# A change to a kernel

A Trainium2 kernel in raw Bass. Each change is traced through the code before it is run; then its result is given, and at the end why.

## The inputs

From the reference program:

~~~python
kernel_name = 'mk_recurrent_d2_jaxref_r4_040c70'
~~~

The reference program's inputs, by name, type and shape:

~~~text
L0_attn_x: float32 [1, 2048, 512]
L0_attn_Wk: float32 [512, 512]
L0_attn_Wv: float32 [512, 512]
L0_attn_Wr: float32 [512, 512]
L0_attn_Wo: float32 [512, 512]
L0_attn_tm_k: float32 [1, 1, 512]
L0_attn_tm_v: float32 [1, 1, 512]
L0_attn_tm_r: float32 [1, 1, 512]
L0_attn_time_decay: float32 [512]
L0_attn_time_first: float32 [512]
L0_attn_ln_g: float32 [512]
L0_attn_ln_b: float32 [512]
L0_ffn_gate_w: float32 [2, 512]
L0_ffn_w_gate: float32 [2, 2048, 512]
L0_ffn_w_up: float32 [2, 2048, 512]
L0_ffn_w_down: float32 [2, 512, 2048]
L1_attn_Wq_sem: float32 [512, 512]
L1_attn_Wk_sem: float32 [512, 128]
L1_attn_Wq_geo: float32 [512, 512]
L1_attn_Wk_geo: float32 [512, 128]
L1_attn_Wv: float32 [512, 256]
L1_attn_Wo: float32 [1024, 512]
L1_attn_logit_scale: float32 [16]
L1_ffn_shared_w1: float32 [2, 512, 352]
L1_ffn_shared_b1: float32 [2, 352]
L1_ffn_shared_w2: float32 [2, 352, 512]
L1_ffn_shared_b2: float32 [2, 512]
L1_ffn_routed_w1: float32 [16, 512, 352]
L1_ffn_routed_b1: float32 [16, 352]
L1_ffn_routed_w2: float32 [16, 352, 512]
L1_ffn_routed_b2: float32 [16, 512]
L1_ffn_centroids: float32 [16, 512]
L1_ffn_bias: float32 [16]
~~~

## The kernel

This version passes the check below. Parts that the changes do not touch are left out, as marked.

~~~python
from contextlib import ExitStack
import concourse.bass as bass
from concourse import mybir
F32 = mybir.dt.float32
F32R = mybir.dt.float32r
ALU = mybir.AluOpType
ACT = mybir.ActivationFunctionType
AX = mybir.AxisListType
P = 128
D = 512
KC = D // P
T = 2048
NT = T // P
TB = 4
BLK = T // TB
TPB = BLK // P
WCOLS = 3072
H, HKV, DV = 16, 4, 64
MBLK, NPOOL, WIN = 64, 28, 256
HI, LO = 0, 1
PASSES = [(HI, HI), (HI, LO), (LO, HI)]
def f32(ap):
    return ap.bitcast(F32)
class Pools:
    def __init__(self, nc, ctx, tag):
        self.nc, self.ctx, self.tag, self.sems = nc, ctx, tag, []
        ctx.callback(self.give_back)
    def sb(self, name, shape, dt=F32):
        return self.ctx.enter_context(self.nc.sbuf_tensor(f"{self.tag}_{name}", shape, dt))
    def ps(self, name, shape, dt=F32):
        return self.ctx.enter_context(self.nc.psum_tensor(f"{self.tag}_ps_{name}", shape, dt))
    def sem(self, name):
        self.sems.append(self.nc.alloc_semaphore(f"{self.tag}_{name}"))
        return self.sems[-1]
    def give_back(self):
        self.nc.clear_and_free_semaphores(self.sems)
        self.nc.all_engine_barrier()
class Chain:
    def __init__(self, eng, sem, base=0):
        self.eng, self.sem, self.n = eng, sem, base
# ... lines 41 to 44 left out
def shared_experts_stage(nc, A, router, keep, xnT_dram, rows_dram, base_dram):
    FC, G = 3, 2
    HID = FC * P
    DOWN = KC * HID
    with ExitStack() as ctx:
        a = Pools(nc, ctx, "shared")
        raw = keep.pre[:, 0:WCOLS]
        w = [[a.sb(f"w{j}{'hl'[s]}", [P, WCOLS], F32R) for s in (HI, LO)] for j in range(G)]
        h = [[a.sb(f"h{j}{'hl'[s]}", [P, FC, BLK], F32R) for s in (HI, LO)] for j in range(2)]
# ... lines 54 to 88 stand in the diff
            sp.wait_ge(s_w, 2)
            sp.dma_start(keep.pre[:, 0:KC * KVW], A["att_kv"].rearrange("p c n -> p (c n)")).then_inc(s_ahead, 16)
# ... lines 91 to 96 left out
        def _(pool):
            for k in range(G * TB):
# ... lines 99 to 102 left out
                if k == 1:
                    pool.wait_ge(s_whi, 2)
                    nc.gpsimd.tensor_tensor(w[1][LO][:], raw, f32(w[1][HI][:]), ALU.subtract).then_inc(s_w, 1)
# ... lines 106 to 120 stand in the diff
                        act.wait_ge(s_h, (k - 1) * FC + f + 1)
                    nc.scalar.activation(h32[f][:], hb[f][:], ACT.Relu, bias=b1[:, f, g:g + 1]).then_inc(s_h32, 1)
# ... lines 123 to 126 left out
                    nc.scalar.copy(h[k % 2][HI][:, f, :], h32[f][:]).then_inc(s_hhi, 1)
                if k == 1:
# ... lines 129 to 137 stand in the diff
                    dve.wait_ge(s_rows, 16)
                for tt in range(TPB):
                    tile = k % TB * TPB + tt
                    dve.wait_ge(s_y, k * TPB + tt + 1)
                    nc.vector.tensor_tensor(y[:, tile, :], yb[tt][:], y[:, tile, :], ALU.add).then_inc(s_yadd, 1)
        @block.tensor
# ... lines 144 to 150 stand in the diff
                    for c in range(KC):
                        col = c * HID + f * P
                        for n, (p, q) in enumerate(PASSES):
                            last = nc.tensor.matmul(hb[f][:], w[g][p][:, col:col + P],
                                                    xn[q][:, TPB * tb:TPB * tb + TPB, c, :],
                                                    start=(c == 0 and n == 0), stop=(c == KC - 1 and n == 2))
                    last.then_inc(s_hid, 1)
            def down(k):
# ... lines 159 to 164 stand in the diff
                        pe.wait_ge(s_yadd, (k - 1) * TPB + tt + 1)
                    for f in range(FC):
                        for n, (p, q) in enumerate(PASSES):
                            last = nc.tensor.matmul(yb[tt][:], h[k % 2][p][:, f, tt * P:(tt + 1) * P],
# ... lines 169 to 180 stand in the diff
                hidden(k)
                env.tensor_step(pe, k)
# ... lines 183 to 186 left out
def logits_tensor(nc, pe, moving, wt, s_wt, yb, lgT, s_lgT, ident, E, ps, s_lg, s_parts=None):
    pe.wait_ge(s_wt, 1)
    for b in range(TB):
        if s_parts:
            pe.wait_ge(s_parts[b], 32)
        for c in range(KC):
            for n, (p, q) in enumerate(PASSES):
                last = nc.tensor.matmul(yb[b][0:E, :], wt[p][:, c, :], moving(q, c, b),
                                        start=(c == 0 and n == 0), stop=(c == KC - 1 and n == 2))
        last.then_inc(s_lg, 1)
    pe.wait_ge(s_lgT, TB)
    for t in range(NT):
        last = nc.tensor.transpose(ps[:, t, :], lgT[t // TPB][:, t % TPB * P:(t % TPB + 1) * P], ident[0:E, 0:E])
    last.then_inc(s_lg, 1)
RT = NT + 1
RP = NT // 2
RU = RP + 1
RBLOCKS = (4, 2, 1, 1)
RB = len(RBLOCKS) + 1
RG = 16
RW = KC * 2 * P + D
def front_stage(nc, A, keep, xT_dram, xs_dram):
    E = 2
    with ExitStack() as ctx:
        a = Pools(nc, ctx, "front")
        ident = a.sb("ident", [P, P])
# ... lines 213 to 226 left out
        lg = a.sb("logits", [P, NT])
# ... lines 228 to 236 left out
        table = a.sb("table", [P, 2 * RB])
        cases = a.sb("cases", [P, RP + 1])
        choice = a.sb("choice", [P, 2 * RB - 2, RP + 1])
        banks = [a.ps(f"xT{i}", [P, KC, P]) for i in range(4)]
# ... lines 241 to 249 left out
        s_dot = a.sem("logits_summed")
# ... lines 251 to 254 left out
        s_std = a.sem("std_ready")
# ... lines 256 to 270 left out
        def tiles(b):
            return slice(TPB * b, TPB * b + TPB)
        @block.sync
        def _(sp):
# ... lines 275 to 277 left out
            sp.dma_start(ident[:], A["ident"]).then_inc(s_id, 16)
# ... lines 279 to 300 left out
        def _(dve):
# ... lines 302 to 316 left out
            def scale(b):
                dve.wait_ge(s_std, b + 1)
# ... lines 319 to 324 left out
            def logits(first, last):
                for t in range(first, last):
                    dve.wait_ge(s_xn, t + 1)
                    if t >= 2:
                        dve.wait_ge(s_dot, t - 1)
                    nc.vector.scalar_tensor_tensor(terms[t % 2][:], y[:, t, :], 1.0, gd[:], ALU.mult, ALU.mult,
                                                   accum_out=lg[:, t:t + 1]).then_inc(s_dot, 1)
# ... lines 332 to 340 left out
            def places(b):
# ... lines 342 to 344 left out
                nc.vector.tensor_copy(keep.place[:, tiles(b)], keep.spot[:, tiles(b)]).then_inc(s_pos, 1)
# ... lines 346 to 425 left out
        def _(pe):
            def turn(t):
                pe.wait_ge(s_xn, t + 1)
                if t >= 4:
                    pe.wait_ge(s_wh, t - 3)
                for c in range(KC):
                    last = nc.tensor.transpose(banks[t % 4][:, c, :], y[:, t, c * P:(c + 1) * P], ident[:])
                last.then_inc(s_tr, 1)
# ... lines 434 to 457 left out
def routed_ffn_stage(nc, w_dram, xs_dram, ys_dram, ident_dram, keep, xT_dram):
    GU = 2 * P
    DOWN = KC * GU
# ... lines 461 to 466 left out
    START = [sum(ITEMS[:u]) for u in range(NI)]
    ITEM_BLOCK = [BLOCK_OF[t // 2] for t in START]
    def tiles(n):
# ... lines 470 to 472 left out
    with ExitStack() as ctx:
# ... lines 474 to 476 left out
        xs = [a.sb(f"xs{'hl'[s]}", [P, KC, RT * P], F32R) for s in (HI, LO)]
        y = keep.rows
        ident = a.sb("ident", [P, P])
        raw = [a.sb(f"raw{i}", [P, RW]) for i in range(2)]
        w = [[a.sb(f"w{b}{'hl'[s]}", [P, RW], F32R) for s in (HI, LO)] for b in range(RB)]
# ... lines 482 to 484 left out
        hT = [[a.sb(f"hT{i}{'hl'[s]}", [P, QR], F32R) for s in (HI, LO)] for i in range(2)]
        gb = [a.ps(f"gate{i}", [P, QR]) for i in range(2)]
        ub = [a.ps(f"up{i}", [P, QR]) for i in range(2)]
        yb = [a.ps(f"y{i}", [P, D]) for i in range(2)]
        hp = a.ps("h32", [P, QR])
        turned = a.ps("x", [P, KC, P])
# ... lines 491 to 496 left out
        s_raw = [a.sem(f"raw_loaded{i}") for i in range(2)]
        s_whi = a.sem("w_hi_ready")
        s_w = a.sem("w_ready")
# ... lines 500 to 600 left out
        def _(act):
# ... lines 602 to 616 left out
            def body(i, first, last):
                def step(k, n, j, u, start, entering):
# ... lines 619 to 629 left out
                    if not isinstance(k, int) or k >= 2:
                        act.wait_ge(s_y, 2 * RT * i + tiles(n - 1))
# ... lines 632 to 639 left out
        def _(dve):
# ... lines 641 to 645 left out
            def first_low(m):
                dve.wait_ge(s_whi, m + 1)
                nc.vector.tensor_tensor(w[m][LO][:], raw[m % 2][:], f32(w[m][HI][:]), ALU.subtract).then_inc(s_w, 1)
# ... lines 649 to 659 left out
            def add(i, n, parts, fresh):
                for tt in parts:
                    g, t = tiles(n) + tt, START[n % NI] + tt
                    dve.wait_ge(s_y, 2 * RT * i + g + 1)
                    if fresh:
                        nc.vector.tensor_copy(y[:, t, :], yb[g % 2][:]).then_inc(s_yadd, 1)
                    else:
                        nc.vector.tensor_tensor(y[:, t, :], yb[g % 2][:], y[:, t, :], ALU.add).then_inc(s_yadd, 1)
# ... lines 668 to 705 left out
        def _(pe):
# ... lines 707 to 716 left out
            def half(n, u, bank, side, steps, sem=True):
                wu, cols = w[ITEM_BLOCK[u]], ITEMS[u] * P
                rows = slice(START[u] * P, START[u] * P + cols)
# ... lines 720 to 734 left out
            def down(i, k, n, parts):
# ... lines 736 to 738 left out
                for tt in parts:
                    g = tiles(n) + tt
                    if not isinstance(i, int) or 2 * RT * i + g >= 2:
                        pe.wait_ge(s_yadd, 2 * RT * i + g - 1)
# ... lines 743 to 746 left out
            def body(i, first, last):
                def step(k, n, j, u, start, entering):
# ... lines 749 to 755 left out
                    if START[u] // 2 in FIRST_OF:
                        pe.wait_ge(s_w, 2 * RB * i + RB * j + ITEM_BLOCK[u] + 1)
# ... lines 758 to 769 left out
                    else:
# ... lines 771 to 773 left out
                        nc.tensor.transpose(turned[:, 0, :], single[:], ident[:]).then_inc(s_T, 1)
# ... lines 775 to 780 left out
def time_mix_stage(nc, A, keep, xT_dram, ys_dram, x1_dram, rows_dram, xnT_dram):
# ... lines 782 to 784 left out
    STEPS = KC * TB
    with ExitStack() as ctx:
# ... lines 787 to 794 stand in the diff
        e2v = [a.sb(f"e2v{i}", [P, BLK]) for i in range(2)]
# ... lines 796 to 802 stand in the diff
        x_in = [a.sb(f"x_in{i}", [P, D]) for i in range(2)]
        y = [a.sb(f"y{i}", [P, D]) for i in range(2)]
        part = [[a.sb(f"part{i}{'hl'[s]}", [P, KC, P], F32R) for s in (HI, LO)] for i in range(2)]
# ... lines 806 to 814 left out
        ident = a.sb("ident", [P, P])
        eps = a.sb("eps", [P, 1])
        one = a.sb("one", [P, 1])
# ... lines 818 to 825 stand in the diff
        s_set = a.sem("constants_set")
# ... lines 827 to 833 left out
        s_k = a.sem("k_summed")
        s_v = a.sem("v_summed")
        s_r = a.sem("r_summed")
# ... lines 837 to 856 left out
        s_std = a.sem("std_ready")
# ... lines 858 to 879 left out
        s_bs = a.sem("block_sums")
# ... lines 881 to 890 stand in the diff
        def walk(step):
            for s in range(STEPS):
                step(s, s // KC, s % KC)
        @block.sync
        def _(sp):
# ... lines 896 to 907 left out
            def store_parts(j):
                sp.wait_ge(s_lo, j + 1)
                for s in (HI, LO):
                    sp.dma_start(xnT_dram[s, j, :, :], f32(part[j % 2][s][:]).rearrange("p c n -> p (c n)"))\
                      .then_inc(s_ps[j % 2], 16)
            sp.dma_start(vec[:], A["mix_vec"]).then_inc(s_vec, 16)
            for m in range(4):
                sp.dma_start(w[m][:], A["mix_w"][m, :, :, :]).then_inc(s_w[m], 16)
# ... lines 916 to 921 stand in the diff
                    if 1 <= b + 1 < TB:
# ... lines 923 to 943 left out
            for s_m in (s_mk, s_mv, s_mr):
# ... lines 945 to 950 stand in the diff
            store_x1(9)
            load_rows(11)
# ... lines 953 to 958 stand in the diff
                store_rows(j)
# ... lines 960 to 967 left out
                    store_parts(j - 2)
# ... lines 969 to 980 stand in the diff
            def diff(b):
                need(pool, s_x, 16 * b)
                need(pool, s_mr, KC * b)
                for h in range(2):
                    cs = slice(2 * h, 2 * h + 2)
# ... lines 986 to 1000 left out
            def gate(b, halves=(0, 1)):
                for h in halves:
                    cs = slice(2 * h, 2 * h + 2)
# ... lines 1004 to 1007 left out
            def gather(j):
# ... lines 1009 to 1011 left out
                nc.gpsimd.indirect_dma_start(
                    out=g[t][:], out_offset=None, in_=ys_dram,
                    in_offset=bass.IndirectOffsetOnAxis(ap=keep.pos[:, j:j + 1], axis=0)).then_inc(s_g[t], 16)
# ... lines 1015 to 1052 left out
        def _(dve):
# ... lines 1054 to 1061 left out
            def blend(m, b):
                sem, done = ((s_mk, s_k), (s_mv, s_v), (s_mr, s_r))[m]
# ... lines 1064 to 1069 left out
            def peak(s):
# ... lines 1071 to 1076 left out
                dve.wait_ge(s_k, s + 1)
# ... lines 1078 to 1082 left out
                nc.vector.tensor_tensor(E[s % 2][:, 3, :], kp[s % 2][:], pp[:, 0:BLK], ALU.subtract).then_inc(s_beta, 1)
            def sums(s):
# ... lines 1085 to 1094 left out
                dve.wait_ge(s_v, s + 1)
                nc.vector.tensor_tensor(f2v[:], vp[s % 2][:], e[:, 1, :], ALU.mult).then_inc(s_f2v, 1)
                nc.vector.tensor_tensor(e2v[s % 2][:], vp[s % 2][:], e[:, 3, :], ALU.mult).then_inc(s_e2v, 1)
# ... lines 1098 to 1109 left out
            def centre(b):
                dve.wait_ge(s_mean, b + 1)
                for h in range(2):
                    cs = slice(2 * h, 2 * h + 2)
                    nc.vector.tensor_tensor(wkv[b % 2][:, cs], wkv[b % 2][:, cs],
                                            mq[:].unsqueeze(1).to_broadcast([P, 2, BLK]), ALU.subtract).then_inc(s_ctr, 1)
            def norm(b):
                dve.wait_ge(s_std, b + 1)
                nc.vector.reciprocal(rstd[:], rstd[:]).then_inc(s_rs, 1)
                dve.wait_ge(s_rs, b + 1)
                for h in range(2):
                    cs = slice(2 * h, 2 * h + 2)
# ... lines 1122 to 1136 left out
            def invert(k):
                pair = slice(k % 2 * 2, k % 2 * 2 + 2)
                dve.wait_ge(s_sd, k + 1)
                nc.vector.reciprocal(istd[:, pair], istd[:, pair]).then_inc(s_is, 1)
            def row_norm(j):
# ... lines 1142 to 1144 left out
                need(dve, s_ys[j % 2], 16 * (j // 2))
                nc.vector.tensor_scalar(y[j % 2][:], g[t][:], mv[:, t, 0:1], istd[:, t:t + 1],
# ... lines 1147 to 1153 stand in the diff
                  .then_inc(s_lo, 1)
            blend(K_, 0)
# ... lines 1156 to 1162 left out
            def step(s, b, c):
                q = b - 2
                if s < STEPS:
# ... lines 1166 to 1198 left out
                if 0 <= s - 1 < STEPS:
# ... lines 1200 to 1209 left out
                        row_norm(TPB * q + 2)
                if 0 <= s - 2 < STEPS:
# ... lines 1212 to 1218 stand in the diff
            gate_out(8)
            gate_out(9)
# ... lines 1221 to 1261 left out
        def _(act):
# ... lines 1263 to 1279 left out
            def gates(b, pair):
                for c in (2 * pair, 2 * pair + 1):
                    act.wait_ge(s_r, KC * b + c + 1)
# ... lines 1283 to 1287 left out
            def squares(b):
                for h in range(2):
                    cs = slice(2 * h, 2 * h + 2)
                    act.wait_ge(s_ctr, 2 * b + h + 1)
                    need(act, s_var, b)
                    nc.scalar.activation(sq[:, cs], wkv[b % 2][:, cs], ACT.Square).then_inc(s_sq, 1)
            def std(b):
                act.wait_ge(s_var, b + 1)
                need(act, s_nrm, 2 * b)
                nc.scalar.activation(rstd[:], mq[:], ACT.Sqrt, bias=eps[:]).then_inc(s_std, 1)
# ... lines 1298 to 1302 left out
            def silu(j):
                t = j % TPB
                act.wait_ge(s_g[t], 16 * (j // TPB + 1))
                nc.scalar.activation(g[t][:], g[t][:], ACT.Silu, scale=keep.top[:, j:j + 1]).then_inc(s_si, 1)
            def row_std(k):
                pair = slice(k % 2 * 2, k % 2 * 2 + 2)
                act.wait_ge(s_ag, 2 * k + 2)
                need(act, s_y, 2 * k - 2)
                nc.scalar.activation(istd[:, pair], mv[:, pair, 1], ACT.Sqrt, bias=eps[:]).then_inc(s_sd, 1)
# ... lines 1312 to 1318 stand in the diff
                if c >= 2 and 0 <= q < TB:
                    high(TPB * q + c - 2)
                elif c < 2 and 0 <= q - 1 < TB:
                    high(TPB * (q - 1) + c + 2)
                if s < STEPS:
# ... lines 1324 to 1360 left out
        def _(pe):
            pe.wait_ge(s_set, 5)
            def project(bank, m, c, sem):
# ... lines 1364 to 1372 left out
            def key(s):
                b, c = s // KC, s % KC
                if s == 0:
                    pe.wait_ge(s_w[K_], 16)
# ... lines 1377 to 1380 left out
            def value(s):
                b, c = s // KC, s % KC
                if s == 0:
                    pe.wait_ge(s_w[V_], 16)
# ... lines 1385 to 1388 left out
            def gates(b, pair):
                if b == 0 and pair == 0:
                    pe.wait_ge(s_w[R_], 16)
# ... lines 1392 to 1402 left out
            def variance(b):
                pe.wait_ge(s_ctr, 2 * b + 2)
                average(sq, s_var, lambda k: pe.wait_ge(s_sq, 2 * b + k // 2 + 1))
            def output(j):
                b, t = j // TPB, j % TPB
                if j == 0:
                    pe.wait_ge(s_w[O_], 16)
# ... lines 1410 to 1426 left out
            def turn(j):
                if j == 0:
# ... lines 1429 to 1438 stand in the diff
            def step(s, b, c):
                q = b - 2
# ... lines 1441 to 1447 left out
                if s + 2 < STEPS:
                    key(s + 2)
                if c == 0 and 0 <= q - 1 < TB:
                    turn(TPB * (q - 1) + 3)
                if s + 1 < STEPS:
                    value(s + 1)
                if c >= 1 and 0 <= q < TB:
                    turn(TPB * q + c - 1)
# ... lines 1456 to 1464 left out
            turn(7)
            mean(TB - 1)
# ... lines 1467 to 1472 stand in the diff
            output(13)
            turn(10)
# ... lines 1475 to 1489 stand in the diff
        tri, ids, keep_on = consts[:, 0:P], consts[:, P:P + NT], consts[:, P + NT:P + 2 * NT]
        at = P + 2 * NT
# ... lines 1492 to 1506 left out
        base = a.sb("base", [P, E])
# ... lines 1508 to 1513 left out
        unit_found = [a.sb(f"unit_found{i}", [P, MW]) for i in range(3)]
        unit_off = a.sb("unit_off", [P, MW])
# ... lines 1516 to 1524 stand in the diff
        s_sel = a.sem("sel_ready")
        s_cnt = a.sem("counted")
# ... lines 1527 to 1529 left out
        place = flat[1][:, E * NT:2 * E * NT].rearrange("p (t e) -> p t e", e=E)
        mine, prod = (flat[i][:, 2 * E * NT:3 * E * NT].rearrange("p (t e) -> p t e", e=E) for i in range(2))
        go_on = flat[0][:, 2 * E * NT:3 * E * NT].rearrange("p (e t) -> p e t", t=NT)
# ... lines 1533 to 1551 stand in the diff
            other = part.unsqueeze(2).to_broadcast([P, 4, E, E])
# ... lines 1553 to 1612 left out
        def shares(dve):
            for s in range(TOP):
                link(nc.vector.tensor_scalar(mine, rank[:], float(s), None, ALU.is_equal))
                link(nc.vector.tensor_tensor(prod, mine, sc[:], ALU.mult))
                link(nc.vector.tensor_reduce(keep.gate4[:, s, :], prod, AX.X, ALU.add))
# ... lines 1618 to 1636 left out
        def vector_step(dve, k):
# ... lines 1638 to 1644 stand in the diff
            if k < 4:
# ... lines 1646 to 1651 left out
                places(dve)
# ... lines 1653 to 1663 stand in the diff
                    last = nc.tensor.matmul(yb[b][0:E, :], cen[p][:, c, :], keep.xn[q][:, TPB * b:TPB * b + TPB, c, :],
                                            start=(c == 0 and n == 0), stop=(c == KC - 1 and n == 2))
            last.then_inc(s_lg, 1)
        def turn(pe):
            pe.wait_ge(s_lgT, TB)
            pe.wait_ge(s_in, 16 * 4)
            for t in range(NT):
                last = nc.tensor.transpose(ps[:, t, :], lgT[t // TPB][:, t % TPB * P:(t % TPB + 1) * P], ident[0:E, 0:E])
            last.then_inc(s_lg, 1)
# ... lines 1673 to 1679 left out
        env.sync, env.prepare, env.vector_step, env.sigmoid = sync, prepare, vector_step, sigmoid
        env.logits, env.turn, env.tensor_step = logits, turn, tensor_step
        env.tensor_before_y = lambda pe: pe.wait_ge(s_read, 1)
        return env
    return router
MR = 256
# ... lines 1686 to 1688 left out
MF = 3
# ... lines 1690 to 1694 left out
def routed_experts_stage(nc, A, xn_dram, ys_dram, keep):
    W1, W2 = KC * MF * P, MF * D
    with ExitStack() as ctx:
# ... lines 1698 to 1700 left out
        w1 = [[a.sb(f"w1_{j}{'hl'[s]}", [P, W1], F32R) for s in (HI, LO)] for j in range(2)]
        w2 = [[a.sb(f"w2_{j}{'hl'[s]}", [P, W2], F32R) for s in (HI, LO)] for j in range(2)]
        b1 = [a.sb(f"b1_{j}", [P, MF]) for j in range(2)]
        x_in = [[a.sb(f"x_in{j}{tt}", [P, D]) for tt in range(2)] for j in range(2)]
        xs = [a.sb(f"xs{'hl'[s]}", [P, KC, MR], F32R) for s in (HI, LO)]
        h = [[a.sb(f"h{j}{'hl'[s]}", [P, MF, MR], F32R) for s in (HI, LO)] for j in range(2)]
        y = a.sb("y", [P, 2, D])
        ident = a.sb("ident", [P, P])
# ... lines 1709 to 1712 left out
        rows = a.sb("hidden_rows", [P, MF * P])
# ... lines 1714 to 1716 left out
        yb = [a.ps(f"y{i}", [P, D]) for i in range(2)]
# ... lines 1718 to 1721 left out
        s_b1 = a.sem("b1_ready")
        s_w1hi = a.sem("w1_hi_ready")
        s_w1 = a.sem("w1_ready")
# ... lines 1725 to 1780 left out
        def bank(i, m, tt):
# ... lines 1782 to 1815 left out
        def _(sp):
# ... lines 1817 to 1819 left out
            sp.dma_start(ident[:], A["ident"]).then_inc(s_id, 16)
# ... lines 1821 to 1827 left out
            def run(i, m):
                if head(i, m) and exists(i, next_head(i, m, 2)):
                    n = next_head(i, m, 2)
                    src = weights_of(A["moe_w1"], i, n)
                    wait(sp, s_w1, unit(i, m) + 1)
# ... lines 1833 to 2012 left out
KS, KG, KX, VV, KVW = 0, P, 2 * P, 3 * P, 3 * P + 256
def kv_tiles(nc, ctx, keep):
    def pair(name, shape):
        return [ctx.enter_context(nc.sbuf_tensor(f"{name}{'hl'[s]}", shape, F32R, side="right")) for s in (HI, LO)]
    keep.kbd = pair("kbd", [P, HKV, 2, 32])
    keep.kwin = pair("kwin", [P, HKV, 2, WIN])
    keep.vbd = pair("vbd", [P, HKV, 2, 2, DV])
    keep.vwin = pair("vwin", [P, 2, HKV, 3, DV])
    keep.kq = pair("kq", [P, 2, HKV, 4, 32])
def raw_tiles(nc, ctx, keep):
    keep.raw_o = ctx.enter_context(nc.sbuf_tensor("raw_o", [P, KC * 2 * D], F32, side="right"))
    keep.raw_q = ctx.enter_context(nc.sbuf_tensor("raw_q", [P, KC, 2 * D], F32, side="right"))
def folded_tiles(nc, ctx, keep):
    keep.vw = ctx.enter_context(nc.sbuf_tensor("folded_v", [P, 2, HKV, D], F32R, side="right"))
    keep.mq = ctx.enter_context(nc.sbuf_tensor("folded_q", [P, 2, KC, D], F32R, side="right"))
    keep.wqg = [ctx.enter_context(nc.sbuf_tensor(f"wq_geo{'hl'[s]}", [P, KC, D], F32R, side="right")) for s in (HI, LO)]
def keys_values_stage(nc, A, keep):
    with ExitStack() as ctx:
        a = Pools(nc, ctx, "kv")
        xn = keep.xn
        raw = keep.pre[:, 0:KC * KVW].rearrange("p (c n) -> p c n", c=KC)
        w = [a.sb(f"w{'hl'[s]}", [P, KC, KVW], F32R) for s in (HI, LO)]
# ... lines 2035 to 2039 left out
        bars = [a.sb(f"bar{'hl'[s]}", [P, KC, 4, 32], F32R) for s in (HI, LO)]
        geo = a.sb("geo", [P, 32])
        kp = [a.sb(f"kp{'hl'[s]}", [P, 2, 32], F32R) for s in (HI, LO)]
        kw = [a.sb(f"kw{'hl'[s]}", [P, 2, WIN], F32R) for s in (HI, LO)]
# ... lines 2044 to 2047 left out
        bS = a.ps("sem", [P, WIN + 32])
# ... lines 2049 to 2066 left out
        s_whi = a.sem("w_hi_ready")
        s_w = a.sem("w_ready")
# ... lines 2069 to 2072 left out
        s_k = a.sem("geo_summed")
# ... lines 2074 to 2318 left out
def window_stage(nc, A, keep, xnT_dram, last_dram):
    PAIRS, W0 = 8, NT - 2
    with ExitStack() as ctx:
        a = Pools(nc, ctx, "win")
        kbd, kwin, vbd, vwin, kq = keep.kbd, keep.kwin, keep.vbd, keep.vwin, keep.kq
        wqg, vw, mq = keep.wqg, keep.vw, keep.mq
# ... lines 2325 to 2327 left out
        wo = [a.sb(f"wo{'hl'[s]}", [P, PAIRS, D], F32R) for s in (HI, LO)]
        qT = [a.sb(f"qT{'hl'[s]}", [P, PAIRS, 2 * P], F32R) for s in (HI, LO)]
        xw = [a.sb(f"xw{'hl'[s]}", [P, 2, KC, P], F32R) for s in (HI, LO)]
        pTw = [[a.sb(f"pTw{i}{'hl'[s]}", [P, 2 * P], F32R) for s in (HI, LO)] for i in range(2)]
# ... lines 2332 to 2337 left out
        ident = a.sb("ident", [P, P])
# ... lines 2339 to 2347 left out
        tb = a.ps("turned", [P, D])
# ... lines 2349 to 2363 left out
        s_whi = a.sem("wq_hi_ready")
# ... lines 2365 to 2375 left out
        s_v = a.sem("v_turned")
# ... lines 2377 to 2640 left out
        def _(pe):
# ... lines 2642 to 2716 left out
            def turn(u):
                if u:
                    pe.wait_ge(s_plo, 3 * u)
                else:
                    pe.wait_ge(s_psw, 2)
                for x in range(2):
                    if x == 0:
                        pe.wait_ge(s_pa, 2 * u + 2)
                    else:
                        pe.wait_ge(s_pb, u + 1)
                    for h in range(2):
                        for kt in range(2):
                            last = nc.tensor.transpose(xb[x][:, 2 * h + kt, :], sw[u % 2][:, 2 * x + h, kt * P:(kt + 1) * P],
                                                       ident[:])
                    last.then_inc(s_pt, 1)
                pe.wait_ge(s_ppp, u + 1)
                nc.tensor.transpose(tb[:, 0:P], pp[u % 2][:].rearrange("p h k -> p (h k)"), ident[:]).then_inc(s_ppt, 1)
# ... lines 2734 to 2766 left out
def attention_stage(nc, A, keep, xnT_dram, base_dram, ys_dram, x1_dram, last_dram, out_dram):
    NR, TOP, NX = NT - 2, 4, 3
    ORDER = [NT - 2, NT - 1] + list(range(NR))
    with ExitStack() as ctx:
        a = Pools(nc, ctx, "att")
        wqg, vw, mq, kq = keep.wqg, keep.vw, keep.mq, keep.kq
        xq = [[a.sb(f"xq{i}{'hl'[s]}", [P, KC, P], F32R) for s in (HI, LO)] for i in range(NX)]
# ... lines 2774 to 2778 left out
        ident = a.sb("ident", [P, P])
# ... lines 2780 to 2782 left out
        qT = [a.sb(f"qT{'hl'[s]}", [P, HKV, P], F32R) for s in (HI, LO)]
# ... lines 2784 to 2786 left out
        pT = [a.sb(f"pT{'hl'[s]}", [P, HKV, P], F32R) for s in (HI, LO)]
        rows = [[a.sb(f"rows{i}_{s}", [P, D]) for s in range(TOP)] for i in range(2)]
# ... lines 2789 to 2816 left out
        s_p = a.sem("probs_ready")
# ... lines 2818 to 2924 left out
        def _(dve):
# ... lines 2926 to 2942 left out
            def probs(i):
# ... lines 2944 to 2952 left out
                nc.vector.tensor_tensor(p[:], p[:], inv[:].unsqueeze(2).to_broadcast([P, H, 32]), ALU.mult)\
                  .then_inc(s_p, 1)
            def mix(k):
# ... lines 2956 to 3008 left out
        def _(pe):
# ... lines 3010 to 3027 left out
            def turn_p(i):
                pe.wait_ge(s_p, i + 1)
# ... lines 3030 to 3055 left out
            def output(i):
# ... lines 3057 to 3059 left out
                for g in range(HKV):
                    for n, (u, v) in enumerate(PASSES):
# ... lines 3062 to 3079 left out
def program(nc, A, out):
    with ExitStack() as ctx:
        def scratch(name, shape=(T, D)):
            return nc.dram_tensor(name, shape, F32, kind="Internal").ap()
        x1, xT = scratch("x1"), scratch("xT", (P, KC, T))
        xnT, base, xn_rows = scratch("xnT", (2, NT, P, KC * P)), scratch("base"), scratch("xn_rows")
# ... lines 3086 to 3126 stand in the diff
                    keys_values_stage(nc, A, keep)
            cp.close()
            folded_tiles(nc, c, keep)
            window_stage(nc, A, keep, xnT, last)
            routed_experts_stage(nc, A, xn_rows, ys1, keep)
            attention_stage(nc, A, keep, xnT, base, ys1, x1, last, out)
def kernel(**inp):
# ... lines 3134 to 3137 left out
    arrays, A = {}, {}
    def give(name, a):
        a = np.ascontiguousarray(a)
        arrays["in_" + name] = a
        A[name] = nc.dram_tensor("in_" + name, a.shape, mybir.dt.from_np(a.dtype), kind="ExternalInput").ap()
# ... lines 3143 to 3147 left out
    give("ident", np.eye(P, dtype=np.float32))
# ... lines 3149 to 3155 left out
    for n in range(RP + 1):
        left, first, second = n, 0, n
        for size in RBLOCKS:
# ... lines 3159 to 3163 left out
            else:
                second = second + size
# ... lines 3166 to 3174 left out
    FH = 384
    w1 = np.concatenate([inp["L1_ffn_shared_w1"], inp["L1_ffn_routed_w1"]])
    w2 = np.concatenate([inp["L1_ffn_shared_w2"], inp["L1_ffn_routed_w2"]])
    b1 = np.concatenate([inp["L1_ffn_shared_b1"], inp["L1_ffn_routed_b1"]])
    b2 = np.concatenate([inp["L1_ffn_shared_b2"], inp["L1_ffn_routed_b2"]])
    G, F = b1.shape
    w1 = np.pad(w1, ((0, 0), (0, 0), (0, FH - F))).reshape(G, KC, P, FH).transpose(0, 2, 1, 3).reshape(G, P, KC * FH)
    w2 = np.concatenate([w2, b2[:, None, :], np.zeros((G, FH - F - 1, D), w2.dtype)], axis=1)
    b1 = np.concatenate([b1, np.ones((G, 1), b1.dtype), np.zeros((G, FH - F - 1), b1.dtype)], axis=1)
    w2 = w2.reshape(G, 3, P, D).transpose(0, 2, 1, 3).reshape(G, P, 3 * D)
    b1 = b1.reshape(G, 3, P).transpose(0, 2, 1)
# ... lines 3186 to 3234 left out
~~~

## The check

Each version is built for the chip and then run in the instruction-level simulator with its race detector on. The run must end, and the outputs must be finite and agree with the reference within bounds. A version can fail by a data race, a semaphore race, a deadlock, NaN or inf, wrong values, a read of memory that it has not written, or a refusal by the build. The simulator fills memory that was never written with NaN and refuses most reads of bytes that still belong to an earlier tile. The race detector takes semaphore waits and drains, with what follows from them, as order. Queue order serves between TensorE's matmuls and transposes, except in the row-tile case below; on another engine it does not order a compute instruction's write after an earlier compute instruction's read, whatever the distance. It also counts as data races, when nothing orders them, two engines on one PSUM bank and 32-partition quadrant, reads included; two matmuls from different row tiles of one tiling mode into one bank and quadrant; and two Pool instructions in which different Q7 cores both read or both write the same 16 partitions, the cores being counted from each operand's start partition. A wait on an engine's compute instruction covers its earlier compute instructions. Most reads of SBUF or PSUM bytes last written under another tensor's name are refused, padding included.

## Change 1, to the kernel above

~~~diff
--- before.py
+++ after.py
@@ -54,35 +54,36 @@
         h32 = [a.sb(f"h32_{f}", [P, BLK]) for f in range(FC)]
         b1 = a.sb("b1", [P, FC, G])
         hb = [a.ps(f"hid{b}", [P, BLK]) for b in range(FC)]
-        yb = [a.ps(f"y{b}", [P, D]) for b in range(TPB)]
+        yb = [*keep.banks, *(a.ps(f"y{b}", [P, D]) for b in range(2, TPB))]
         s_raw = a.sem("raw_loaded")
         s_ahead = a.sem("kv_w_loaded")
         s_b1 = a.sem("b1_loaded")
         s_whi = a.sem("w_hi_ready")
         s_w = a.sem("w_ready")
+        s_w1hi = a.sem("first_w1_hi_ready")
+        s_w1 = a.sem("first_w1_ready")
         s_hid = a.sem("hidden_summed")
         s_h32 = a.sem("h32_ready")
         s_hhi = a.sem("h_hi_ready")
         s_h = a.sem("h_ready")
         s_y = a.sem("y_summed")
         s_yadd = a.sem("y_added")
-        s_parts = [a.sem(f"xn_parts_loaded{b}") for b in range(TB)]
+        s_last_parts = a.sem("last_xn_parts_loaded")
         s_rows = a.sem("rows_loaded")
         s_base = a.sem("base_stored")
+        parts_loaded = keep.parts_loaded
+        a.sems += parts_loaded
         env = router(a, yb)
         block = ctx.enter_context(nc.Block())
         xn, y = keep.xn, keep.y
         @block.sync
         def _(sp):
-            env.sync(sp, 0)
-            for b in range(TB):
-                tiles = slice(TPB * b, TPB * b + TPB)
-                for s in (HI, LO):
-                    sp.dma_start(f32(xn[s][:, tiles]).rearrange("p t c n -> p t (c n)"),
-                                 xnT_dram[s, tiles, :, :].rearrange("t p n -> p t n")).then_inc(s_parts[b], 16)
-                if b == 0:
-                    env.sync(sp, 1)
-                    sp.dma_start(b1[:], A["moe_b1"]).then_inc(s_b1, 16)
+            tiles = slice(NT - TPB, NT)
+            for s in (HI, LO):
+                sp.dma_start(f32(xn[s][:, tiles]).rearrange("p t c n -> p t (c n)"),
+                             xnT_dram[s, tiles, :, :].rearrange("t p n -> p t n")).then_inc(s_last_parts, 16)
+            sp.dma_start(b1[:], A["moe_b1"]).then_inc(s_b1, 16)
+            env.sync(sp)
             sp.dma_start(y[:], rows_dram.rearrange("(t p) d -> p t d", p=P)).then_inc(s_rows, 16)
             sp.wait_ge(s_w, 1)
             sp.dma_start(raw, A["moe_shared"][1, :, :]).then_inc(s_raw, 16)
@@ -106,15 +107,18 @@
         @block.scalar
         def _(act):
             def weights_hi(g):
-                if g:
-                    act.wait_ge(s_raw, 16)
+                act.wait_ge(s_raw, 16)
                 nc.scalar.copy(w[g][HI][:], raw).then_inc(s_whi, 1)
-            weights_hi(0)
+            nc.scalar.copy(w[0][HI][:, 0:DOWN], raw[:, 0:DOWN]).then_inc(s_w1hi, 1)
+            nc.scalar.copy(w[0][HI][:, DOWN:], raw[:, DOWN:]).then_inc(s_whi, 1)
+            env.sigmoid(act, 0)
+            env.sigmoid(act, 1)
             act.wait_ge(s_b1, 16)
             for k in range(G * TB):
                 g = k // TB
-                for b in ((0,), (1,), (2, 3))[k] if k < 3 else ():
-                    env.sigmoid(act, b)
+                if k == 2:
+                    env.sigmoid(act, 2)
+                    env.sigmoid(act, 3)
                 for f in range(FC):
                     act.wait_ge(s_hid, k * FC + f + 1)
                     if k:
@@ -129,9 +133,12 @@
                     weights_hi(1)
         @block.vector
         def _(dve):
-            env.prepare(dve)
+            dve.wait_ge(s_w1hi, 1)
+            nc.vector.tensor_tensor(w[0][LO][:, 0:DOWN], raw[:, 0:DOWN], f32(w[0][HI][:, 0:DOWN]), ALU.subtract)\
+              .then_inc(s_w1, 1)
             dve.wait_ge(s_whi, 1)
-            nc.vector.tensor_tensor(w[0][LO][:], raw, f32(w[0][HI][:]), ALU.subtract).then_inc(s_w, 1)
+            nc.vector.tensor_tensor(w[0][LO][:, DOWN:], raw[:, DOWN:], f32(w[0][HI][:, DOWN:]), ALU.subtract).then_inc(s_w, 1)
+            env.prepare()
             for k in range(G * TB):
                 env.vector_step(dve, k)
                 if k == 0:
@@ -144,7 +151,12 @@
         def _(pe):
             def hidden(k):
                 g, tb = k // TB, k % TB
-                pe.wait_ge(s_w, g + 1)
+                if g:
+                    pe.wait_ge(s_w, 2)
+                else:
+                    pe.wait_ge(s_w1, 1)
+                    if tb < TB - 1:
+                        pe.wait_ge(parts_loaded[tb], 32)
                 for f in range(FC):
                     if k:
                         pe.wait_ge(s_h32, (k - 1) * FC + f + 1)
@@ -159,6 +171,7 @@
                 g = k // TB
                 pe.wait_ge(s_h, (k + 1) * FC)
                 if k == 0:
+                    pe.wait_ge(s_w, 1)
                     env.tensor_before_y(pe)
                 for tt in range(TPB):
                     if k:
@@ -169,12 +182,10 @@
                                                     w[g][q][:, DOWN + f * D:DOWN + (f + 1) * D],
                                                     start=(f == 0 and n == 0), stop=(f == FC - 1 and n == 2))
                     last.then_inc(s_y, 1)
-            env.logits(pe, 0, s_parts[0])
             hidden(0)
-            env.logits(pe, 1, s_parts[1])
             hidden(1)
-            env.logits(pe, 2, s_parts[2])
-            env.logits(pe, 3, s_parts[3])
+            env.logits(pe, 2, parts_loaded[2])
+            env.logits(pe, 3, s_last_parts)
             env.turn(pe)
             down(0)
             for k in range(2, G * TB):
@@ -787,8 +798,7 @@
         a = Pools(nc, ctx, "mix")
         x = mix_x(keep)
         d = [keep.pre[:, KC * (BLK + 1):PRE].rearrange("p (c n) -> p c n", c=2), a.sb("d", [P, 2, BLK])[:]]
-        w = [a.sb(f"w{m}", [P, KC, D]) for m in range(4)]
-        mix = [a.sb(f"mix{m}", [P, KC, BLK]) for m in range(3)]
+        w, mix, sq = keep.room[0:4], keep.room[4:7], keep.room[7]
         state = a.sb("state", [P, 3, KC, BLK + 1])
         E = [a.sb(f"e{i}", [P, 4, BLK]) for i in range(2)]
         f2v = a.sb("f2v", [P, BLK])
@@ -796,7 +806,6 @@
         den = [a.sb(f"den{i}", [P, BLK]) for i in range(2)]
         num = [a.sb(f"num{i}", [P, BLK]) for i in range(2)]
         wkv = [a.sb(f"wkv{i}", [P, KC, BLK]) for i in range(2)]
-        sq = a.sb("sq", [P, KC, BLK])
         r = [a.sb(f"r{i}", [P, KC, BLK]) for i in range(2)]
         rstd = a.sb("rstd", [P, BLK])
         g = [a.sb(f"g{t}", [P, D]) for t in range(TPB)]
@@ -818,8 +827,8 @@
         kp = [a.ps(f"k{i}", [P, BLK]) for i in range(2)]
         vp = [a.ps(f"v{i}", [P, BLK]) for i in range(2)]
         ro = [a.ps(f"ro{i}", [P, BLK]) for i in range(2)]
-        mq = a.ps("moment", [P, BLK])
-        tx = a.ps("xT", [P, KC, P])
+        mq = keep.banks[1]
+        tx = keep.banks[0][:].rearrange("p (c n) -> p c n", c=KC)
         s_vec = a.sem("vectors_loaded")
         s_id = a.sem("ident_loaded")
         s_w = [a.sem(f"weights_loaded{m}") for m in range(4)]
@@ -881,10 +890,15 @@
         s_lo = a.sem("lo_ready")
         s_ps = [a.sem(f"parts_stored{i}") for i in range(2)]
         s_ahead = a.sem("shared_w_loaded")
+        s_cin = a.sem("centroids_loaded")
+        s_chi = a.sem("centroids_hi_ready")
+        s_cen = a.sem("centroids_ready")
+        s_lg = a.sem("logits_summed")
+        s_parts = [a.sem(f"xn_parts_loaded{b}") for b in range(TB - 1)]
         block = ctx.enter_context(nc.Block())
         LAST = TPB * (TB - 2)
         def turned(j):
-            return tx if j < LAST else (kp[0], vp[0], kp[1], vp[1])[j % 4]
+            return keep.banks[0] if j < LAST else (kp[0], vp[0], kp[1], vp[1])[j % 4]
         def need(eng, sem, n):
             if n > 0:
                 eng.wait_ge(sem, n)
@@ -916,6 +930,13 @@
             sp.dma_start(ident[:], A["ident"]).then_inc(s_id, 16)
             load_rows(0)
             load_rows(1)
+            sp.dma_start(keep.cen_raw[:], A["moe_cen"]).then_inc(s_cin, 16)
+            def load_parts(b):
+                for i in range(2):
+                    sp.wait_ge(s_ps[i], 32 * (TPB * b + TPB) // 2)
+                for s in (HI, LO):
+                    sp.dma_start(f32(keep.xn[s][:, TPB * b:TPB * b + TPB]).rearrange("p t c n -> p t (c n)"),
+                                 xnT_dram[s, TPB * b:TPB * b + TPB, :, :].rearrange("t p n -> p t n")).then_inc(s_parts[b], 16)
             def step(s, b, c):
                 q = b - 2
                 if c == 0:
@@ -945,6 +966,9 @@
                 sp.wait_ge(s_m, KC * TB)
             sp.wait_ge(s_d, 2 * TB)
             sp.dma_start(keep.pre[:, 0:WCOLS], A["moe_shared"][0, :, :]).then_inc(s_ahead, 16)
+            for s_p in (s_k, s_v, s_r):
+                sp.wait_ge(s_p, STEPS)
+            load_parts(0)
             store_parts(6)
             store_x1(8)
             load_rows(10)
@@ -953,6 +977,7 @@
             store_parts(7)
             store_x1(10)
             load_rows(12)
+            load_parts(1)
             store_x1(11)
             load_rows(13)
             for j in range(8, 12):
@@ -969,12 +994,15 @@
             store_parts(14)
             store_rows(15)
             store_parts(15)
+            load_parts(2)
             sp.wait_ge(s_ahead, 16)
             for t in range(TPB):
                 sp.wait_ge(s_x1s[t], 16 * TB)
             for i in range(2):
                 sp.wait_ge(s_ys[i], 16 * NT // 2)
                 sp.wait_ge(s_ps[i], 32 * NT // 2)
+            keep.parts_loaded = s_parts
+            a.sems = [s for s in a.sems if s not in s_parts]
         @block.gpsimd
         def _(pool):
             pool.wait_ge(s_set, 5)
@@ -1147,7 +1175,7 @@
                                         ALU.subtract, ALU.mult).then_inc(s_y, 1)
             def low(j):
                 dve.wait_ge(s_hi, j + 1)
-                src = turned(j)[:].rearrange("p (c n) -> p c n", n=P) if j >= LAST else tx[:]
+                src = turned(j)[:].rearrange("p (c n) -> p c n", n=P) if j >= LAST else tx
                 nc.vector.tensor_reduce(keep.sums[:, :, 2 * j:2 * j + 2], src
                                         .rearrange("p c (b m) -> p c b m", m=MBLK), AX.X, ALU.add).then_inc(s_bs, 1)
                 nc.vector.tensor_tensor(part[j % 2][LO][:], src, f32(part[j % 2][HI][:]), ALU.subtract)\
@@ -1212,7 +1240,11 @@
                     divide(s - 2)
             walk(step)
             b = TB - 1
+            dve.wait_ge(s_cin, 16)
+            nc.vector.tensor_copy(keep.cen[HI][:], keep.cen_raw[:]).then_inc(s_chi, 1)
             sums(STEPS - 1)
+            dve.wait_ge(s_chi, 1)
+            nc.vector.tensor_tensor(keep.cen[LO][:], keep.cen_raw[:], f32(keep.cen[HI][:]), ALU.subtract).then_inc(s_cen, 1)
             low(6)
             divide(STEPS - 2)
             divide(STEPS - 1)
@@ -1312,7 +1344,7 @@
             def high(j):
                 act.wait_ge(s_t, j + 1)
                 need(act, s_ps[j % 2], 32 * (j // 2))
-                src = turned(j)[:].rearrange("p (c n) -> p c n", n=P) if j >= LAST else tx[:]
+                src = turned(j)[:].rearrange("p (c n) -> p c n", n=P) if j >= LAST else tx
                 nc.scalar.copy(part[j % 2][HI][:], src).then_inc(s_hi, 1)
             def step(s, b, c):
                 q = b - 2
@@ -1429,10 +1461,18 @@
                     pe.wait_ge(s_id, 16)
                 pe.wait_ge(s_y, j + 1)
                 need(pe, s_lo, j if j < LAST else j - 3 if j >= LAST + 4 else 0)
-                out = turned(j)[:].rearrange("p (c n) -> p c n", n=P) if j >= LAST else tx[:]
+                out = turned(j)[:].rearrange("p (c n) -> p c n", n=P) if j >= LAST else tx
                 for c in range(KC):
                     last = nc.tensor.transpose(out[:, c, :], y[j % 2][:, c * P:(c + 1) * P], ident[:])
                 last.then_inc(s_t, 1)
+            def logits(b):
+                pe.wait_ge(s_parts[b], 32)
+                for c in range(KC):
+                    for n, (p, q) in enumerate(PASSES):
+                        last = nc.tensor.matmul(keep.banks[b][0:16, :], keep.cen[p][:, c, :],
+                                                keep.xn[q][:, TPB * b:TPB * b + TPB, c, :],
+                                                start=(c == 0 and n == 0), stop=(c == KC - 1 and n == 2))
+                last.then_inc(s_lg, 1)
             key(0)
             value(0)
             key(1)
@@ -1467,6 +1507,9 @@
             output(10)
             variance(TB - 1)
             output(11)
+            pe.wait_ge(s_cen, 1)
+            pe.wait_ge(s_lo, LAST)
+            logits(0)
             turn(8)
             turn(9)
             output(12)
@@ -1475,15 +1518,18 @@
             turn(11)
             output(14)
             output(15)
-            for j in range(12, NT):
-                turn(j)
+            turn(12)
+            turn(13)
+            pe.wait_ge(s_std, TB)
+            logits(1)
+            turn(14)
+            turn(15)
 def top4_router(nc, A, keep):
     E, TOP = 16, 4
     def router(a, yb):
         env = Stage()
         ident = a.sb("ident", [P, P])
-        raw = a.sb("cen_raw", [P, KC, E])
-        cen = [a.sb(f"cen{'hl'[s]}", [P, KC, E], F32R) for s in (HI, LO)]
+        cen = keep.cen
         bias = a.sb("bias", [P, E])
         lower = a.sb("lower", [P, E, E])
         consts = a.sb("consts", [P, P + 2 * NT + 20 + 3 * MW])
@@ -1516,9 +1562,7 @@
         counts = a.ps("counts", [P, 2, NT, E])
         ps = yb[0][:, 0:NT * E].rearrange("p (t e) -> p t e", e=E)
         s_in = a.sem("router_loaded")
-        s_cin = a.sem("centroids_loaded")
         s_c = a.sem("router_chain")
-        s_cen = a.sem("centroids_ready")
         s_lg = a.sem("logits_summed")
         s_lgT = a.sem("sigmoid_rows")
         s_read = a.sem("scores_read")
@@ -1533,19 +1577,13 @@
         more = flat[1][:, E * NT:E * NT + 20 * E].rearrange("p (e k) -> p e k", k=20)
         later = flat[0][:, 3 * E * NT:4 * E * NT].rearrange("p (t e) -> p t e", e=E)
         past = flat[0][:, 0:MW * E].rearrange("p (i e) -> p i e", e=E)
-        def sync(sp, late):
-            if not late:
-                sp.dma_start(raw[:], A["moe_cen"]).then_inc(s_cin, 16)
-                return
+        def sync(sp):
             for dst, src in ((ident, A["ident"]), (bias, A["moe_bias"]), (lower, A["moe_lower"]),
                              (consts, A["moe_consts"])):
                 sp.dma_start(dst[:], src).then_inc(s_in, 16)
         link = Chain(nc.vector, s_c)
-        def prepare(dve):
+        def prepare():
             link(nc.vector.memset(ones[:], 1.0))
-            dve.wait_ge(s_cin, 16)
-            link(nc.vector.tensor_copy(cen[HI][:], raw[:]))
-            nc.vector.tensor_tensor(cen[LO][:], raw[:], f32(cen[HI][:]), ALU.subtract).then_inc(s_cen, 1)
         def ranks(b):
             part = sc[:, 4 * b:4 * b + 4, :]
             g4, e4 = (m[:].rearrange("p t (i j) -> p t i j", j=E) for m in (gt, eq))
@@ -1638,7 +1676,7 @@
             if k == 0:
                 dve.wait_ge(s_in, 16 * 4)
                 link(nc.vector.tensor_copy(keep.ids[:], ids))
-                dve.wait_ge(s_lg, TB + 1)
+                dve.wait_ge(s_lg, 3)
                 nc.vector.tensor_tensor(sc[:], ps, bias[:].unsqueeze(1).to_broadcast([P, NT, E]), ALU.add)\
                   .then_inc(s_read, 1)
                 dve.wait_ge(s_read, 1)
@@ -1653,11 +1691,10 @@
             if k == 6:
                 shares(dve)
         def sigmoid(act, b):
-            act.wait_ge(s_lg, b + 1)
+            if b >= 2:
+                act.wait_ge(s_lg, b - 1)
             nc.scalar.activation(lgT[b], yb[b][0:E, :], ACT.Sigmoid).then_inc(s_lgT, 1)
         def logits(pe, b, s_part):
-            if b == 0:
-                pe.wait_ge(s_cen, 1)
             pe.wait_ge(s_part, 32)
             for c in range(KC):
                 for n, (p, q) in enumerate(PASSES):
@@ -3086,41 +3123,48 @@
         keep = Keep()
         def parts(c, tag, shape):
             return [c.enter_context(nc.sbuf_tensor(f"{tag}{'hl'[s]}", shape, F32R)) for s in (HI, LO)]
+        with ExitStack() as shared_room:
+            keep.cen_raw = shared_room.enter_context(nc.sbuf_tensor("cen_raw", [P, KC, 16], F32))
+            keep.cen = parts(shared_room, "cen", [P, KC, 16])
         keep.pos4 = ctx.enter_context(nc.sbuf_tensor("pos4", [P, 4, NT], mybir.dt.uint32))
         keep.row4 = ctx.enter_context(nc.sbuf_tensor("row4", [P, 4, NT], F32))
+        keep.gate4 = ctx.enter_context(nc.sbuf_tensor("gate4", [P, 4, NT], F32))
         keep.idx = ctx.enter_context(nc.sbuf_tensor("token_list", [P, MG], mybir.dt.uint32))
-        keep.gate4 = ctx.enter_context(nc.sbuf_tensor("gate4", [P, 4, NT], F32))
         keep.ids = ctx.enter_context(nc.sbuf_tensor("ids", [P, NT], F32))
         keep.expert = ctx.enter_context(nc.sbuf_tensor("expert", [P, MW], mybir.dt.int32))
         xs, ys = scratch("xs"), scratch("ys", (RT * P, D))
         keep.sums = ctx.enter_context(nc.sbuf_tensor("xn_sums", [P, KC, 2 * NT], F32))
+        keep.pos = ctx.enter_context(nc.sbuf_tensor("pos", [P, NT], mybir.dt.uint32))
+        keep.top = ctx.enter_context(nc.sbuf_tensor("top", [P, NT], F32))
         cp = ExitStack()
         keep.pre = cp.enter_context(nc.sbuf_tensor("ahead", [P, PRE], F32))
-        with ExitStack() as c0:
-            keep.pos = c0.enter_context(nc.sbuf_tensor("pos", [P, NT], mybir.dt.uint32))
-            keep.top = c0.enter_context(nc.sbuf_tensor("top", [P, NT], F32))
-            keep.table = c0.enter_context(nc.sbuf_tensor("table", [P, 2 * RB], mybir.dt.int32))
-            keep.place = c0.enter_context(nc.sbuf_tensor("place", [P, NT], mybir.dt.uint32))
-            keep.spot = c0.enter_context(nc.sbuf_tensor("spot", [P, NT], F32))
-            keep.second = c0.enter_context(nc.sbuf_tensor("second", [P, NT], F32))
-            keep.paired = c0.enter_context(nc.sbuf_tensor("paired", [P, 1], F32))
-            keep.turnback = c0.enter_context(nc.sbuf_tensor("turnback", [P, 1], F32))
-            c_rows = c0.enter_context(ExitStack())
-            keep.rows = c_rows.enter_context(nc.sbuf_tensor("rows0", [P, RT, D], F32))
-            keep.y = keep.rows[:, 0:NT, :]
-            keep.scattered = nc.alloc_semaphore("front_rows_scattered")
-            keep.tail_stored = nc.alloc_semaphore("front_tail_stored")
-            front_stage(nc, A, keep, xT, xs)
-            routed_ffn_stage(nc, A["ffn_w"], xs, ys, A["ident"], keep, xT)
-            c_rows.close()
-            time_mix_stage(nc, A, keep, xT, ys, x1, xn_rows, xnT)
+        c_rows = ExitStack()
+        keep.table = c_rows.enter_context(nc.sbuf_tensor("table", [P, 2 * RB], mybir.dt.int32))
+        keep.place = c_rows.enter_context(nc.sbuf_tensor("place", [P, NT], mybir.dt.uint32))
+        keep.spot = c_rows.enter_context(nc.sbuf_tensor("spot", [P, NT], F32))
+        keep.second = c_rows.enter_context(nc.sbuf_tensor("second", [P, NT], F32))
+        keep.paired = c_rows.enter_context(nc.sbuf_tensor("paired", [P, 1], F32))
+        keep.turnback = c_rows.enter_context(nc.sbuf_tensor("turnback", [P, 1], F32))
+        keep.rows = c_rows.enter_context(nc.sbuf_tensor("rows0", [P, RT, D], F32))
+        keep.y = keep.rows[:, 0:NT, :]
+        keep.scattered = nc.alloc_semaphore("front_rows_scattered")
+        keep.tail_stored = nc.alloc_semaphore("front_tail_stored")
+        front_stage(nc, A, keep, xT, xs)
+        routed_ffn_stage(nc, A["ffn_w"], xs, ys, A["ident"], keep, xT)
+        c_rows.close()
         ys1, last = scratch("ys1", (MG * P, D)), scratch("last", (2 * P, D))
         with ExitStack() as c:
             with ExitStack() as c2:
+                with ExitStack() as shared_room:
+                    keep.room = [shared_room.enter_context(nc.sbuf_tensor(f"room{i}", [P, KC, D], F32)) for i in range(8)]
                 keep.xn = parts(c2, "xn1", [P, NT, KC, P])
+                c_ps = c2.enter_context(ExitStack())
+                keep.banks = [c_ps.enter_context(nc.psum_tensor(f"bank{i}", [P, BLK], F32)) for i in range(2)]
+                time_mix_stage(nc, A, keep, xT, ys, x1, xn_rows, xnT)
                 with ExitStack() as c3:
                     keep.y = c3.enter_context(nc.sbuf_tensor("y1", [P, NT, D], F32))
                     shared_experts_stage(nc, A, top4_router(nc, A, keep), keep, xnT, xn_rows, base)
+                c_ps.close()
                 kv_tiles(nc, c, keep)
                 with ExitStack() as c3:
                     raw_tiles(nc, c3, keep)
~~~

### Trace

1. Hunks in order.
- Shared stage: `yb` becomes `keep.banks` plus two own banks. New `s_w1hi`, `s_w1`, `s_last_parts`; `parts_loaded` comes from the mix stage.
- Shared sync loads tiles 12..15 only, then `b1`, then the router constants.
- Shared scalar: `w[0][HI]` is copied in two halves, and sigmoids 0 and 1 run first without a wait. Shared vector: LO in two halves, then `prepare()`.
- Shared tensor: `hidden`, `down` and the `logits` order change.
- Mix stage: `w`, `mix`, `sq` become `keep.room[0..7]`; `mq`, `tx` become `keep.banks[1]`, `[0]`. New centroid load and split, `load_parts`, `logits(0)`, `logits(1)`.
- Router: centroid work removed, `s_lg` wait 5 becomes 3.
- Program: `cen_raw`/`cen` are allocated and released before `pos4`; `gate4` moves up; `pos`, `top` move out; `room` lies under `xn1`; two PSUM banks are kept.

2. Centroid overlay. `cen_raw` takes 4*16*4 = 256 bytes per partition and `cen` takes 256 each. After release, `pos4`, `row4`, `gate4` (4*16*4 = 256 each) take the same 768 bytes. Does anything write them before the last centroid read? `cen_raw` is read only in the mix stage. `cen` is last read by shared `logits(3)`. DVE `places` and `shares` (k = 6) follow `dve.wait_ge(s_lg, 3)`. `s_lg` counts logits(2), logits(3), turn, so 3 means all matmuls are done. The early write `keep.ids` lies after `idx`, outside the 768 bytes. This closes.

3. Centroid producers: the DMA raises `s_cin` to 16; DVE waits 16, copies HI (`s_chi`), waits 1, subtracts LO (`s_cen`). PE waits `s_cen` 1, and a wait covers earlier DVE work. Operands are F32R as before. Closed.

4. Room against xn. Each room tensor is 4*512*4 = 8 KiB; xn HI (32 KiB) covers room 0..3 and xn LO covers room 4..7. `load_parts(b)` writes four tiles, 8 KiB, in each: room[b] and room[4+b], that is `w[b]` and `mix[b]`. Are these still read? SP waits `s_k`, `s_v`, `s_r` at STEPS = 16, one per projection (`KC * b + c + 1` tops out at 16), so every matmul on w0..2 and mix0..2 is complete, and the mix writes precede those. `w[3]` (output) and `sq` sit under tiles 12..15, loaded only in the shared stage, after `give_back`'s all-engine barrier. The other readers of `mix`, if any, are in left-out lines; nothing printed shows one.

5. DRAM source of `load_parts`. b = 0 waits `s_ps[i]` >= 64; each part adds 32, so parts 0,2 and 1,3. Could part 4's DMAs fill the count early, as the Trainium skill's DMA page warns for shared semaphores? `high(4)` waits `s_ps[0]` >= 64 before part 4 is even made, and SP's store waits `s_lo` 5, so the first two are fully landed. b = 1: 128, parts 4..7, with store 7 printed above it and store 8 only in the later loop `range(8, 12)`. b = 2: 192, and `high(12)` has already required 192 on the even side, `high(13)` on the odd. No mixed count.

6. Bank 0. `logits(0)` overwrites what `turn(0..7)` wrote. Readers are `high(7)` and `low(7)`; `low` waits `s_hi`, and PE waits `s_lo` >= LAST = 8. `turn(8)` on uses kp and vp. Bank 1: the last reader of the variance is `std(3)`, and PE waits `s_std` >= 4; `centre(3)` precedes the variance through `s_ctr` 8. Each wait covers its readers.

7. Does PE hang at `logits(0)`? It needs `s_lo` 8, `s_cen` and `s_parts[0]`. SP reaches `load_parts(0)` after its walk; its waits need only projections, which end in PE's walk. The parts it waits on were stored earlier. `low(6)` comes right after `sums(15)`; `high(6)` needs part 4 stored, `high(7)` part 5, both before `load_parts(0)` since the next store printed is 6. `low(7)` lies in left-out DVE lines, but SP's `store_parts(7)` precedes `store_x1(10)`, which fits an early place. `logits(1)` needs `s_parts[1]`, loaded before `store_x1(11)`, and `std(3)`, whose variance PE issued earlier. No cycle appears.

8. Semaphores kept across stages. `a.sems` loses `s_parts` before `give_back`, which reads `self.sems` at exit after the block. `load_parts(2)` may still fly across the stage; shared `logits(2)` waits its 32. `hidden(0)` and `hidden(1)` wait theirs; `hidden(3)` has no own wait, but the same PE waited `s_last_parts` in `logits(3)`. All three are waited before the shared stage clears them. Mix `s_lg` has no waiter; its increments precede turns 14 and 15, which ACT waits through `s_t`.

9. Shared weights: DOWN = 4*384 = 1536. `hidden` reads columns up to 3*384+2*128+128 = 1536, all under `s_w1`; `down(0)` waits `s_w` 1. SP refills `raw` after `s_w` 1: the last DVE half covers the first, and DVE waited on both ACT copies. `s_whi` still goes 1, 2; pool lifts `s_w` to 2; `hidden(4)` waits 2. Correct counts.

10. Sigmoids. 0 and 1 read banks written in the mix stage under the same tensor, after the barrier. 2 and 3 wait `s_lg` 1 and 2. ACT at k = 0, 1 depends on hidden(0), hidden(1), issued before `logits(2)`; then `s_lgT` 4 frees `turn`, `s_lg` 3, `s_read`, `down(0)`. `turn` writes `yb[0]` after sigmoid 0. `down(0)` overwrites banks 1..3 after `s_lgT` 4. No cycle.

11. Chain. `prepare` links one instruction fewer; `Chain` keeps a running count, though the consumers of `s_c` are left out. PSUM: mix 2+6 = 8 banks; shared 3+4+1 = 8. SBUF: the mix stage's 64 KiB moves to xn, unchanged; `pos` and `top` add 128 bytes later.

12. `table`, `place`, `spot` and the others now end before the mix stage; the printed mix lines use only `pos` and `top`, which were moved out. Riskiest new access: loading xn over live `w` and `mix`, closed by `sp.wait_ge(s_p, STEPS)`. The forecast is a pass, with left-out lines as the remaining risk.

Verdict before the run: it passes the check (chance of passing: 82 in 100).

### Result

The version passed the check. It also gave the right result on a Trainium2 chip.

## Why change 1 passed

A near version was refused by the build:

~~~text
AssertionError: ran out of SBUF while allocating tensor kv_sel (dt.float32r[128, 2, 4, 128]); need 4096B, have 3776B (base=145696, top=149472)
  line 3278, in kernel: program(nc, A, o)
  line 3173, in program: keys_values_stage(nc, A, keep)
  line 2087, in keys_values_stage: sel = a.sb("sel", [P, 2, HKV, P], F32R)
  line 29, in sb: return self.ctx.enter_context(self.nc.sbuf_tensor(f"{self.tag}_{name}", shape, dt))
~~~

From that version to this one (the hunks that bear on the fault; one other is left out):

~~~diff
--- before.py
+++ after.py
@@ -3129,23 +3124,26 @@
         def parts(c, tag, shape):
             return [c.enter_context(nc.sbuf_tensor(f"{tag}{'hl'[s]}", shape, F32R)) for s in (HI, LO)]
+        with ExitStack() as shared_room:
+            keep.cen_raw = shared_room.enter_context(nc.sbuf_tensor("cen_raw", [P, KC, 16], F32))
+            keep.cen = parts(shared_room, "cen", [P, KC, 16])
         keep.pos4 = ctx.enter_context(nc.sbuf_tensor("pos4", [P, 4, NT], mybir.dt.uint32))
         keep.row4 = ctx.enter_context(nc.sbuf_tensor("row4", [P, 4, NT], F32))
+        keep.gate4 = ctx.enter_context(nc.sbuf_tensor("gate4", [P, 4, NT], F32))
         keep.idx = ctx.enter_context(nc.sbuf_tensor("token_list", [P, MG], mybir.dt.uint32))
-        keep.gate4 = ctx.enter_context(nc.sbuf_tensor("gate4", [P, 4, NT], F32))
         keep.ids = ctx.enter_context(nc.sbuf_tensor("ids", [P, NT], F32))
         keep.expert = ctx.enter_context(nc.sbuf_tensor("expert", [P, MW], mybir.dt.int32))
         xs, ys = scratch("xs"), scratch("ys", (RT * P, D))
         keep.sums = ctx.enter_context(nc.sbuf_tensor("xn_sums", [P, KC, 2 * NT], F32))
+        keep.pos = ctx.enter_context(nc.sbuf_tensor("pos", [P, NT], mybir.dt.uint32))
+        keep.top = ctx.enter_context(nc.sbuf_tensor("top", [P, NT], F32))
         cp = ExitStack()
         keep.pre = cp.enter_context(nc.sbuf_tensor("ahead", [P, PRE], F32))
-        keep.pos = ctx.enter_context(nc.sbuf_tensor("pos", [P, NT], mybir.dt.uint32))
-        keep.top = ctx.enter_context(nc.sbuf_tensor("top", [P, NT], F32))
-        keep.table = ctx.enter_context(nc.sbuf_tensor("table", [P, 2 * RB], mybir.dt.int32))
-        keep.place = ctx.enter_context(nc.sbuf_tensor("place", [P, NT], mybir.dt.uint32))
-        keep.spot = ctx.enter_context(nc.sbuf_tensor("spot", [P, NT], F32))
-        keep.second = ctx.enter_context(nc.sbuf_tensor("second", [P, NT], F32))
-        keep.paired = ctx.enter_context(nc.sbuf_tensor("paired", [P, 1], F32))
-        keep.turnback = ctx.enter_context(nc.sbuf_tensor("turnback", [P, 1], F32))
         c_rows = ExitStack()
+        keep.table = c_rows.enter_context(nc.sbuf_tensor("table", [P, 2 * RB], mybir.dt.int32))
+        keep.place = c_rows.enter_context(nc.sbuf_tensor("place", [P, NT], mybir.dt.uint32))
+        keep.spot = c_rows.enter_context(nc.sbuf_tensor("spot", [P, NT], F32))
+        keep.second = c_rows.enter_context(nc.sbuf_tensor("second", [P, NT], F32))
+        keep.paired = c_rows.enter_context(nc.sbuf_tensor("paired", [P, 1], F32))
+        keep.turnback = c_rows.enter_context(nc.sbuf_tensor("turnback", [P, 1], F32))
         keep.rows = c_rows.enter_context(nc.sbuf_tensor("rows0", [P, RT, D], F32))
         keep.y = keep.rows[:, 0:NT, :]
@@ -3158,7 +3156,7 @@
         with ExitStack() as c:
             with ExitStack() as c2:
+                with ExitStack() as shared_room:
+                    keep.room = [shared_room.enter_context(nc.sbuf_tensor(f"room{i}", [P, KC, D], F32)) for i in range(8)]
                 keep.xn = parts(c2, "xn1", [P, NT, KC, P])
-                keep.cen_raw = c2.enter_context(nc.sbuf_tensor("cen_raw", [P, KC, 16], F32))
-                keep.cen = parts(c2, "cen", [P, KC, 16])
                 c_ps = c2.enter_context(ExitStack())
                 keep.banks = [c_ps.enter_context(nc.psum_tensor(f"bank{i}", [P, BLK], F32)) for i in range(2)]
~~~

The tightest place that the message shows is SBUF in `keys_values_stage`, later than the stages most edited. The near version's message gives `need 4096B, have 3776B` (149472 - 145696 = 3776), 320 bytes short at `sel`.

Its differing lines kept `table`, `place`, `spot`, `second`, `paired` and `turnback` in `ctx`: 40 + 64 + 64 + 64 + 4 + 4 = 240 bytes per partition unpadded. They also kept `cen_raw` and `cen` in `c2` beside xn: 3 x 256 = 768.

This version puts the six in `c_rows`, closed before the mix stage, and takes the centroids from `shared_room`, whose 768 bytes `pos4`, `row4` and `gate4` then reuse. That returns at least 1008 bytes, more than the 320 missing. Moving `gate4` ahead of `idx` makes the three 256-byte tensors fit that space. `pos` and `top` still add 128 bytes against the passing kernel.

The reuse is safe in the printed lines because `dve.wait_ge(s_lg, 3)` follows the last centroid matmuls before `places` and `shares` write, and `sp.wait_ge(s_p, STEPS)` guards `room[0]` to `room[2]` and `room[4]` to `room[6]` before xn is loaded over them; the bytes of `room[3]` and `room[7]` are loaded only in the shared stage, after the barrier in `give_back`. The space rule comes from the message; the overlay is in the code.

The trace in hindsight. The forecast was right. Steps 2 and 4 carried it: they close the two overlays, centroids under `pos4`, `row4`, `gate4`, and `room` under xn. One false detail, step 7: "`low(6)` comes right after `sums(15)`"; the `s_chi` wait and the subtract into `keep.cen[LO]` stand between, which does not change the order found.

Step 11 counted the 128 bytes of growth but formed no total for `keys_values_stage`, the place where the near version was refused; the result settles that it fits. Step 5's loop for store 8 and step 7's place for `low(7)` were guesses over left-out lines, and steps 4 and 11 left other `mix` readers and `s_c` consumers open. The pass shows no fault there in the run; the chip result was right too.

To carry over. When a change lengthens the life of SBUF tensors, even small ones, check the tightest later stage in bytes. When it overlays tensors to win that space, check that the new owner's first write waits for the old owner's last read.
